# A change to a kernel

A Trainium2 kernel in raw Bass. Each change is traced through the code before it is run; then its result is given, and at the end why.

## The inputs

From the reference program:

~~~python
kernel_name = 'mk_seq_postln_d1_jaxref_r4_756a73'
_drawn_inputs = setup_inputs
def setup_inputs(seed: int=0):
    np.random.seed(seed)
    _w = jnp.asarray
    def _L0_attn_setup():
        import jax, jax.numpy as jnp
        from jax import lax
        import numpy as np
        DIM = 256
        HEADS = 16
        B, N = (2, 512)
        def sn_dense(x, W, u, sigma_param):
            v = lax.stop_gradient(W @ u)
            v = lax.stop_gradient(v / jnp.linalg.norm(v, ord=2))
            u2 = lax.stop_gradient(W.T @ v)
            u2 = lax.stop_gradient(u2 / jnp.linalg.norm(u2, ord=2))
            sigma = jnp.einsum('c,cd,d->', v, W, u2)
            return x @ (sigma_param[0] / sigma * W)
        key = jax.random.key(seed)
        ks = jax.random.split(key, 5)
        std = 0.1
        batch = jax.random.normal(ks[0], (B, N, DIM), dtype=jnp.float32)
        W_qkv = jax.random.normal(ks[1], (DIM, 3 * DIM), dtype=jnp.float32) * std
        W_proj = jax.random.normal(ks[2], (DIM, DIM), dtype=jnp.float32) * std
        u_qkv = jax.random.normal(ks[3], (3 * DIM,), dtype=jnp.float32)
        u_qkv = u_qkv / jnp.linalg.norm(u_qkv)
        u_proj = jax.random.normal(ks[4], (DIM,), dtype=jnp.float32)
        u_proj = u_proj / jnp.linalg.norm(u_proj)
        sigma_qkv = jnp.ones((1,), dtype=jnp.float32)
        sigma_proj = jnp.ones((1,), dtype=jnp.float32)
        return {'batch': batch, 'W_qkv': W_qkv, 'u_qkv': u_qkv, 'sigma_qkv': sigma_qkv, 'W_proj': W_proj, 'u_proj': u_proj, 'sigma_proj': sigma_proj}
    _L0_attn_in = _L0_attn_setup()
    def _L0_ffn_setup():
        import jax, jax.numpy as jnp
        import numpy as np
        FP8_MAX = 448.0
        key = jax.random.key(seed)
        k_x, k_w, k_b = jax.random.split(key, 3)
        B, S, IN, OUT = (4, 2048, 256, 256)
        x = jax.random.normal(k_x, (B, S, IN), dtype=jnp.float32)
        w_fp32 = jax.random.normal(k_w, (OUT, IN), dtype=jnp.float32)
        weight_fp8 = w_fp32.astype(jnp.float8_e4m3fn).astype(jnp.float32)
        bias = jax.random.normal(k_b, (OUT,), dtype=jnp.float32)
        input_scale = jnp.ones((1,), dtype=jnp.float32)
        weight_scale = jnp.ones((1,), dtype=jnp.float32)
        return {'x': x, 'weight_fp8': weight_fp8, 'bias': bias, 'input_scale': input_scale, 'weight_scale': weight_scale}
    _L0_ffn_in = _L0_ffn_setup()
    _d = {'L0_attn_batch': _L0_attn_in['batch'], 'L0_attn_W_qkv': _L0_attn_in['W_qkv'], 'L0_attn_u_qkv': _L0_attn_in['u_qkv'], 'L0_attn_sigma_qkv': _L0_attn_in['sigma_qkv'], 'L0_attn_W_proj': _L0_attn_in['W_proj'], 'L0_attn_u_proj': _L0_attn_in['u_proj'], 'L0_attn_sigma_proj': _L0_attn_in['sigma_proj'], 'L0_ffn_weight_fp8': _L0_ffn_in['weight_fp8'], 'L0_ffn_bias': _L0_ffn_in['bias'], 'L0_ffn_input_scale': _L0_ffn_in['input_scale'], 'L0_ffn_weight_scale': _L0_ffn_in['weight_scale']}
    _x0 = _d['L0_attn_batch']
    _d['L0_attn_batch'] = jax.random.normal(jax.random.fold_in(jax.random.key(seed), 1), (16, 1024, 256), dtype=_x0.dtype)
    del _x0
    return _d
def setup_inputs(seed=0):
    import zlib
    import numpy as np
    out = dict(_drawn_inputs(seed))
    spreads = {}
    factors = {}
    for name, (base, spread) in spreads.items():
        noise = np.random.default_rng([zlib.crc32(name.encode()), seed]).standard_normal(out[name].shape)
        drawn = base * np.exp(spread * noise) if base else spread * noise
        out[name] = jnp.asarray(drawn.astype(out[name].dtype))
    for name, factor in factors.items():
        out[name] = (out[name] * factor).astype(out[name].dtype)
    return out
~~~

## The kernel

This version passes the check below. Parts that the changes do not touch are left out, as marked.

~~~python
import concourse.bass as bass
from concourse import mybir
from contextlib import ExitStack
FP32 = mybir.dt.float32
BF16 = mybir.dt.bfloat16
U32 = mybir.dt.uint32
ALU = mybir.AluOpType
ACT = mybir.ActivationFunctionType
AX = mybir.AxisListType
P = 128
NB, N, D = 16, 1024, 256
H, HD = 16, 16
HG = 4
NG = H // HG
GD = HG * HD
HALF = 512
NT = N // P
HT = HALF // P
KC = D // P
SCALE = float(HD) ** -0.5
# ... lines 21 to 27 left out
ROWS = len(Q_PARTS) * HD
STACK = ROWS + 3
class Memory:
    def __init__(self, nc, ctx):
        self.nc, self.ctx = nc, ctx
    def sb(self, name, shape, dt=FP32):
        return self.ctx.enter_context(self.nc.sbuf_tensor(name, shape, dt))
    def ps(self, name, shape, dt=FP32):
        return self.ctx.enter_context(self.nc.psum_tensor(name, shape, dt))
    def sem(self, name):
        return self.ctx.enter_context(self.nc.semaphore(name))
def wait_apart(eng, passed, sem, value):
    eng.wait_ge(sem, value)
    eng.sem_inc(passed, 1)
def wait_past(eng, sem, value):
    if not isinstance(value, int) or value > 0:
        eng.wait_ge(sem, value)
def weights_block(nc, mem, W, A):
    with ExitStack() as ctx:
# ... lines 47 to 68 left out
        t_qkv = m.ps("t_qkv", [P, 2, HALF])
        t_proj = m.ps("t_proj", [P, HALF])
        n_ps = m.ps("n_ps", [P, HALF])
        ffn_ps = m.ps("ffn_ps", [P, KC, D])
        loaded = m.sem("w_loaded")
# ... lines 74 to 84 left out
        with nc.Block() as block:
            @block.sync
            def _(sp):
                for c in range(KC):
                    rows = slice(c * P, (c + 1) * P)
                    sp.dma_start(qkv_raw[:, c, :], A["W_qkv"][rows, :]).then_inc(loaded, 16)
                    sp.dma_start(proj_raw[:, c, :], A["W_proj"][rows, :]).then_inc(loaded, 16)
                    sp.dma_start(ffn_raw[:, c, :], A["weight"][rows, :]).then_inc(loaded, 16)
                sp.dma_start(u_qkv[:], A["u_qkv"].partition_broadcast(P)).then_inc(loaded, 16)
                sp.dma_start(u_proj[:], A["u_proj"].partition_broadcast(P)).then_inc(loaded, 16)
                for i, name in enumerate(("sigma_qkv", "sigma_proj", "input_scale", "weight_scale")):
                    sp.dma_start(scal[:, i:i + 1], A[name].partition_broadcast(P)).then_inc(loaded, 16)
                sp.dma_start(bias_row[:], A["bias"].partition_broadcast(1)).then_inc(loaded, 16)
                sp.wait_ge(parts_ready, 1)
                sp.wait_ge(consts, 4)
                for i in range(3):
                    sp.dma_start(W["bias3"][i:i + 1, :], bias_parts[0:1, i, :]).then_inc(bias_placed, 16)
                sp.wait_ge(bias_placed, 48)
            @block.gpsimd
            def _(pool):
                pool.memset(W["ident"][:], 0.0).then_inc(const_step, 1)
# ... lines 106 to 109 left out
                for mat in (W["ident"], W["ident_b"]):
# ... lines 111 to 123 left out
            def _(pe):
                pe.wait_ge(consts, 1)
                pe.wait_ge(loaded, 16 * loads)
                for o in range(KC):
                    for c in range(KC):
                        last = nc.tensor.transpose(ffn_ps[:, c, o * P:(o + 1) * P],
                                                   ffn_raw[:, o, c * P:(c + 1) * P], W["ident"][:])
# ... lines 131 to 145 left out
            def _(dve):
# ... lines 147 to 152 left out
                dve.wait_ge(loaded, 16 * loads)
                for i, (raw, u, n) in enumerate(((qkv_raw, u_qkv, 3 * D), (proj_raw, u_proj, D))):
                    for c in range(KC):
                        step(nc.vector.tensor_tensor_reduce(
                            out=product[:, 0:n], in0=raw[:, c, :], in1=u[:], scale=1.0, scalar=0.0,
                            op0=ALU.mult, op1=ALU.add, accum_out=wu[:, i, c:c + 1]))
                for i in range(2):
                    for c in range(KC):
                        nc.vector.tensor_copy(wu_wide[:, i, c, :], wu[:, i, c:c + 1].to_broadcast([P, P]))
                nc.vector.tensor_tensor(wu_sq[:], wu[:], wu[:], ALU.mult).then_inc(wu_ready, 1)
                dve.wait_ge(ffn_t_ready, 1)
                step(nc.vector.tensor_scalar(ffn_t[:], ffn_ps[:], scal[:, 3:4], scal[:, 2:3], ALU.mult, ALU.mult))
# ... lines 165 to 173 left out
                nc.vector.reciprocal(W["inv_input_scale"][:], scal[:, 2:3])
# ... lines 175 to 179 left out
                step(nc.vector.tensor_tensor_reduce(
                    out=product[:, 0:3 * D], in0=wtwu[:, 0:3 * D], in1=wtwu[:, 0:3 * D], scale=1.0, scalar=0.0,
                    op0=ALU.mult, op1=ALU.add, accum_out=norms[:, 0:1]))
                step(nc.vector.tensor_tensor_reduce(
                    out=product[:, 0:D], in0=wtwu[:, 3 * D:4 * D], in1=wtwu[:, 3 * D:4 * D], scale=1.0, scalar=0.0,
                    op0=ALU.mult, op1=ALU.add, accum_out=norms[:, 1:2]))
                step(nc.vector.reciprocal(ratio[:], norms[:, 0:2]))
                nc.vector.tensor_tensor(ratio[:], ratio[:], norms[:, 2:4], ALU.mult).then_inc(ratio_ready, 1)
                dve.wait_ge(root_ready, 1)
                step(nc.vector.tensor_tensor(coef[:], coef[:], scal[:, 0:2], ALU.mult))
                for c in range(KC):
                    for part in range(2):
                        nc.vector.tensor_scalar(
                            W["qk"][:, c, :, part * GD:(part + 1) * GD],
                            qkv_raw[:, c, part * D:(part + 1) * D].rearrange("p (g d) -> p g d", g=NG),
                            coef[:, 0:1], None, ALU.mult)
                    nc.vector.tensor_scalar(W["v"][:, c, :], qkv_raw[:, c, 2 * D:3 * D], coef[:, 0:1], None, ALU.mult)
                    nc.vector.tensor_scalar(W["proj"][:, c, :], proj_raw[:, c, :], coef[:, 1:2], None, ALU.mult)
def project_block(nc, W, A, S, nb):
    with ExitStack() as ctx:
        m = Memory(nc, ctx)
        x_in = [m.sb(f"p_x{h}", [P, HT, D]) for h in range(2)]
        x_t = [m.sb(f"p_xt{h}", [P, KC, HALF]) for h in range(2)]
        parts = [m.sb(f"p_parts{h}", [P, 3, NG, HALF], BF16) for h in range(2)]
        left = [m.sb(f"p_left{i}", [P, HALF]) for i in range(2)]
        v_out = [m.sb(f"p_v{h}", [P, NG, HT, GD]) for h in range(2)]
        xt_ps = [m.ps(f"p_xtp{c}", [P, HALF]) for c in range(KC)]
        qk_ps = [m.ps(f"p_qkp{i}", [P, HALF]) for i in range(2)]
        v_ps = [m.ps(f"p_vp{i}", [P, HT // 2, D]) for i in range(2)]
# ... lines 209 to 221 left out
        with nc.Block() as block:
            @block.sync
            def _(sp):
                def load(b, h):
                    rows = A["x"][bass.ds(b * N + h * HALF, HALF), :]
                    sp.dma_start(x_in[h][:], rows.rearrange("(t p) d -> p t d", p=P)).then_inc(x_loaded[h], 16)
                def store(n, b, h):
                    cols = slice(h * HALF, (h + 1) * HALF)
                    sp.wait_ge(lo_ready, NG * (n + 1))
                    for part in range(3):
                        sp.dma_start(S["qk"][bass.ds(b, 1), :, part, :, cols].rearrange("a g r n -> r (a g) n"),
                                     parts[h][:, part]).then_inc(stored[h], 16)
                    sp.wait_ge(v_copied, 2 * n + 2)
                    sp.dma_start(
                        S["v"][bass.ds(b, 1), :, :, h * HT * GD:(h + 1) * HT * GD].rearrange("a g p n -> p (a g) n"),
                        v_out[h][:].rearrange("p g t d -> p g (t d)")).then_inc(stored[h], 16)
                for h in range(2):
                    sp.sem_inc(stored[h], 16)
                    load(0, h)
                with sp.Fori(0, nb - 1) as b:
                    for h in range(2):
                        sp.wait_ge(xt_ready, KC * (2 * b + h + 1))
                        load(b + 1, h)
                        store(2 * b + h, b, h)
                for h in range(2):
                    store(2 * nb - 2 + h, nb - 1, h)
                for h in range(2):
                    sp.wait_ge(stored[h], stores * nb + 16)
            @block.tensor
            def _(pe):
                def transpose_x(n, b, h):
                    pe.wait_ge(x_loaded[h], 16 * (b + 1))
                    for c in range(KC):
                        wait_past(pe, (xt_by_act, xt_by_dve)[c], n)
                        for t in range(HT):
                            last = nc.tensor.transpose(xt_ps[c][:, t * P:(t + 1) * P],
                                                       x_in[h][:, t, c * P:(c + 1) * P], W["ident"][:])
# ... lines 259 to 280 left out
                with pe.Fori(1, nb - 1) as b:
                    for h in range(2):
                        half(2 * b + h, b, h)
                half(2 * nb - 2, nb - 1, 0)
                half(2 * nb - 1, nb - 1, 1, last_half=True)
            def over_halves(eng, half):
                for h in range(2):
                    half(h, 0, h)
                with eng.Fori(1, nb) as b:
# ... lines 290 to 292 left out
            def _(act):
                def copy_xt(n, h):
                    act.wait_ge(xt_ready, KC * n + 1)
                    wait_past(act, v_copied, 2 * (n - 1))
                    nc.scalar.activation(x_t[h][:, 0, :], xt_ps[0][:], ACT.Copy).then_inc(xt_by_act, 1)
                def half(n, b, h):
                    copy_xt(n, h)
                    wait_past(act, stored[h], stores * b + 16)
                    for g in range(NG):
                        act.wait_ge(qk_ready, NG * n + g + 1)
                        nc.scalar.activation(parts[h][:, 0, g, :], qk_ps[g % 2][:], ACT.Copy).then_inc(hi_ready, 1)
                        act.wait_ge(left_ready, NG * n + g + 1)
                        nc.scalar.activation(parts[h][:, 1, g, :], left[g % 2][:], ACT.Copy).then_inc(mid_ready, 1)
                over_halves(act, half)
            @block.vector
            def _(dve):
                def half(n, b, h):
                    dve.wait_ge(xt_ready, KC * n + 2)
                    nc.vector.tensor_copy(x_t[h][:, 1, :], xt_ps[1][:]).then_inc(xt_by_dve, 1)
                    if not isinstance(n, int) or n > 0:
# ... lines 313 to 326 left out
                copy_v(2 * nb - 1, nb - 1, 1)
# ... lines 328 to 335 left out
                over_halves(pool, half)
STEPS = [(c, kt) for c in range(2) for kt in range(HT * (c + 1))]
NS = len(STEPS)
FIRST = {c: STEPS.index((c, 0)) for c in range(2)}
# ... lines 340 to 345 stand in the diff
    c, kt = STEPS[s]
    return kt >= HT * c
N_DIAG = sum(diagonal(s) for s in range(NS))
def diag_index(s):
    return sum(diagonal(i) for i in range(s))
def step_columns(s):
    c, kt = STEPS[s]
    first = max(c * HALF, kt * P)
    return first, (c + 1) * HALF - first
def maxima_jobs():
    out = []
    for qt in range(NT):
        keys = (qt + 1) * P
# ... lines 359 to 380 stand in the diff
            out.append(("split", e[1], 0, e[3]))
        if e[0] == "max" and e[2] == len(MAXIMA) - 1:
# ... lines 383 to 389 stand in the diff
    jobs_spent = steps_spent = 0
    out = [("begin", u, 0)]
    def lay_jobs():
        nonlocal jobs_spent
# ... lines 394 to 401 stand in the diff
                out.append((kind, u + du, x))
    for s in range(NS):
        if s == SPREAD_AT:
            out.append(("spread", u, 0))
        for pair in range(2):
            out.append(("scores", u, s, pair))
            steps_spent += step_columns(s)[1]
            lay_jobs()
        if s >= LAG or not first:
            behind = (s - LAG) % NS
# ... lines 412 to 417 stand in the diff
    return out
def attend_block(nc, W, S, nb):
    loops = nb - 1
    with ExitStack() as ctx:
        m = Memory(nc, ctx)
        q_stack = [m.sb(f"a_q{i}", [P, HG, N], BF16) for i in range(NG)]
        k_stack = [m.sb(f"a_k{i}", [P, HG, N], BF16) for i in range(NG)]
        v_in = [m.sb(f"a_vin{i}", [P, NT, GD]) for i in range(2)]
        v_ones = [m.sb(f"a_v{i}", [P, NT, HG, 2 * HD]) for i in range(2)]
        probs = [m.sb(f"a_probs{i}", [P, HG, HALF]) for i in range(PROBS)]
        neg_max = m.sb("a_neg_max", [P, NT, HG])
        neg_part = m.sb("a_neg_part", [P, 2, HT, HG])
        neg_left = m.sb("a_neg_left", [P, 2, HT, HG])
# ... lines 431 to 438 stand in the diff
        stack_loaded = [m.sem(f"a_stack_loaded{i}") for i in range(NG)]
        v_loaded = [m.sem(f"a_v_loaded{i}") for i in range(2)]
        scores_ready = m.sem("a_scores_ready")
        exp_done = m.sem("a_exp_done")
        causal_done = m.sem("a_causal_done")
        values_done = m.sem("a_values_done")
        evacuated = m.sem("a_evacuated")
        ring_full = m.sem("a_ring_full")
        ring_free = m.sem("a_ring_free")
        maxima_ready = m.sem("a_maxima_ready")
# ... lines 449 to 455 stand in the diff
        v_ones_ready = m.sem("a_v_ones_ready")
        stack_load = 16 * (len(Q_PARTS) + len(K_PARTS))
        shift_load = 16 * HG
        prologue = [("begin", -1, 0), ("spread", -1, 0)]
        prologue += [("max", 0, i) for i in range(MAXIMA_HALF + 3)] + [("shift", 0, 0)]
        prologue += [("max", 0, i) for i in range(MAXIMA_HALF + 3, len(MAXIMA))]
        prologue += group_events(0, first=True)
# ... lines 463 to 469 stand in the diff
        assert at_next - at_loop == NG * JOBS and NG * JOBS % RING == 0
        def run(eng, handle):
            for e in prologue:
                handle(e, 0)
            with eng.Fori(0, loops) as it:
                for e in body:
                    handle(e, it)
            for e in epilogue:
                handle(e, loops)
        with nc.Block() as block:
            @block.sync
            def _(sp):
                def load_group(u, it):
                    b, g, buf = it + u // NG, u % NG, u % NG
                    for r in range(len(Q_PARTS)):
                        rows = slice(r * HD, (r + 1) * HD)
                        for stack, part, first in ((k_stack, K_PARTS[r], GD), (q_stack, Q_PARTS[r], 0)):
                            src = S["qk"][bass.ds(b, 1), g, part, first:first + GD, :]
                            sp.dma_start(stack[buf][rows, :, :], src.rearrange("a (h d) n -> (a d) h n", h=HG)
                                         ).then_inc(stack_loaded[buf], 16)
                    if u >= 2 or not isinstance(it, int) or it > 0:
                        sp.wait_ge(v_spread, NG * it + u - 1)
                    src = S["v"][bass.ds(b, 1), g].rearrange("a p n -> (a p) n")
                    sp.dma_start(v_in[u % 2][:].rearrange("p t d -> p (t d)"), src).then_inc(v_loaded[u % 2], 16)
                def handle(e, it):
                    kind, u, x = e[:3]
                    if kind == "begin":
# ... lines 497 to 500 left out
                        elif not (isinstance(it, int) and it == loops and ahead >= NG):
                            if isinstance(it, int) and it == 0 and u < 1:
                                load_group(ahead, it)
                            else:
                                sp.wait_ge(scores_ready, 2 * NS * (NG * it + u - 1) + 1)
                                load_group(ahead, it)
                    if kind == "shift":
                        sp.wait_ge(ring_free, NG * JOBS * it + e[3] + 1)
# ... lines 509 to 522 stand in the diff
                    kind, u, x = e[:3]
                    group = NG * it + u
                    buf = u % NG
                    start_of_all = isinstance(it, int) and it == 0 and u == 0
                    if kind == "scores":
                        s, pair = x, e[3]
                        first, cols = step_columns(s)
                        c, kt = STEPS[s]
                        if isinstance(it, int) and it == 0 and s == 0 and pair == 0:
                            pe.wait_ge(k_ones_ready, NG)
                            pe.wait_ge(v_ones_ready, 1)
                        if kt == 0 and pair == 0:
                            pe.wait_ge(shift_loaded[c], shift_load * (group + 1))
                        if not (start_of_all and s == 0):
                            pe.wait_ge(exp_done, 2 * NS * group + 2 * s + pair - 1)
                        for i in range(2):
                            h = 2 * pair + i
                            last = nc.tensor.matmul(s_ps[pair][:, i, 0:cols],
                                                    k_stack[buf][0:STACK, h, kt * P:(kt + 1) * P],
                                                    q_stack[buf][0:STACK, h, first:first + cols],
                                                    start=True, stop=True)
                        last.then_inc(scores_ready, 1)
                    if kind == "values":
                        s = x
                        c, kt = STEPS[s]
                        first, cols = step_columns(s)
                        if s == 0:
                            pe.wait_ge(v_spread, group + 1)
                        if kt == 0 and not (start_of_all and c == 0):
                            pe.wait_ge(evacuated, 2 * group + c)
                        pe.wait_ge(exp_done, 2 * NS * group + 2 * s + 2)
                        if diagonal(s):
                            pe.wait_ge(causal_done, N_DIAG * group + diag_index(s) + 1)
                        at = first - c * HALF
                        for h in range(HG):
                            last = nc.tensor.matmul(pv_ps[32 * h:32 * h + 32, at:at + cols],
# ... lines 559 to 565 stand in the diff
                            pe.wait_ge(ring_free, number - RING + 1)
                    if kind == "max":
                        if x == 0:
                            pe.wait_ge(stack_loaded[buf], stack_load * (it + u // NG + 1))
                        qt, h0, heads, k0, n = MAXIMA[x]
                        for h in range(heads):
                            masked = k0 + n == (qt + 1) * P
                            last = nc.tensor.matmul(bank[:, h * n:(h + 1) * n],
                                                    q_stack[buf][0:ROWS, h0 + h, qt * P:(qt + 1) * P],
                                                    k_stack[buf][0:ROWS, h0 + h, k0:k0 + n],
                                                    start=True, stop=not masked)
                            if masked:
                                last = nc.tensor.matmul(bank[:, (h + 1) * n - P:(h + 1) * n], W["ident_b"][:],
                                                        W["causal"][:], start=False, stop=True)
                        last.then_inc(ring_full, 1)
                    if kind == "shift":
                        pe.wait_ge(split_step, 4 * (2 * group + x + 1))
                        for t in range(HT):
                            last = nc.tensor.transpose(bank[:].bitcast(BF16)[0:3 * HG, t * P:(t + 1) * P],
# ... lines 585 to 596 stand in the diff
                def handle(e, it):
                    kind, u, x = e[:3]
                    group = NG * it + u
                    start_of_all = isinstance(it, int) and it == 0 and u == 0
                    if kind == "scores":
                        s, pair = x, e[3]
                        _, cols = step_columns(s)
                        act.wait_ge(scores_ready, 2 * NS * group + 2 * s + pair + 1)
                        if pair == 0 and not (start_of_all and s < PROBS):
                            act.wait_ge(values_done, NS * group + s - PROBS + 1)
                        nc.scalar.activation(probs[s % PROBS][:, 2 * pair:2 * pair + 2, 0:cols],
                                             s_ps[pair][:, :, 0:cols], ACT.Exp, scale=SCALE).then_inc(exp_done, 1)
                    if kind == "evacuate":
# ... lines 610 to 616 stand in the diff
                                         W["ones_b"][ROWS:STACK, 0:1].unsqueeze(2).to_broadcast([3, HG, N]),
                                         ACT.Copy).then_inc(k_ones_ready, 1)
                run(act, handle)
            @block.vector
            def _(dve):
                def handle(e, it):
# ... lines 623 to 629 stand in the diff
                    if kind == "max":
                        qt, h0, heads, k0, n = MAXIMA[x]
                        if qt == 0 and not start_of_all:
                            dve.wait_ge(split_step, 4 * (2 * group - 1))
                        heads_of = slice(h0, h0 + heads)
                        to = neg_max[:, qt, heads_of] if qt < HT else neg_part[:, k0 // HALF, qt - HT, heads_of]
                        nc.vector.tensor_reduce(to, bank[:, 0:heads * n].rearrange("p (h k) -> p h k", h=heads),
                                                AX.X, ALU.max, negate=True).then_inc(ring_free, 1)
                        if x == len(MAXIMA) - 1:
                            if not start_of_all:
                                dve.wait_ge(split_step, 4 * 2 * group)
                            dve.wait_ge(ring_free, number + 1)
                            nc.vector.tensor_tensor(neg_max[:, HT:NT, :], neg_part[:, 0], neg_part[:, 1],
                                                    ALU.min).then_inc(maxima_ready, 1)
                    if kind == "shift":
                        if not start_of_all:
# ... lines 646 to 661 stand in the diff
            @block.gpsimd
            def _(pool):
                def handle(e, it):
                    kind, u, x = e[:3]
                    group = NG * it + u
                    start_of_all = isinstance(it, int) and it == 0 and u == 0
                    if kind == "spread" and not (isinstance(it, int) and it == loops and u == NG - 1):
                        if not (isinstance(it, int) and it == 0 and u < 1):
                            pool.wait_ge(values_done, NS * group)
                        wait_apart(pool, passed, v_loaded[(u + 1) % 2], 16 * (NG // 2 * it + (u + 1) // 2 + 1))
                        nc.gpsimd.tensor_copy(v_ones[(u + 1) % 2][:, :, :, 0:HD],
                                              v_in[(u + 1) % 2][:].rearrange("p t (h d) -> p t h d", h=HG)
                                              ).then_inc(v_spread, 1)
                    if kind == "scores" and e[3] == 1 and diagonal(x):
                        wait_apart(pool, passed, exp_done, 2 * NS * group + 2 * x + 2)
                        block_ = probs[x % PROBS][:, :, 0:P]
                        nc.gpsimd.affine_select(out=block_, in_=block_, compare_op=ALU.is_ge, fill=0.0, base=0,
                                                pattern=[[0, HG], [1, P]], channel_multiplier=-1
                                                ).then_inc(causal_done, 1)
                    if kind == "split":
                        steps = 4 * (2 * group + x)
                        if not start_of_all:
                            pool.wait_ge(shift_loaded[x], shift_load * group)
                        if x == 0:
                            wait_apart(pool, passed, ring_free, NG * JOBS * it + e[3] + 1)
                        else:
                            wait_apart(pool, passed, maxima_ready, group + 1)
                        tiles = slice(x * HT, (x + 1) * HT)
                        part = [shift[:, tiles, :, i] for i in range(3)]
                        nc.gpsimd.tensor_copy(part[0], neg_max[:, tiles]).then_inc(split_step, 1)
                        pool.wait_ge(split_step, steps + 1)
                        nc.gpsimd.tensor_tensor(neg_left[:, x], neg_max[:, tiles], part[0],
                                                ALU.subtract).then_inc(split_step, 1)
                        wait_apart(pool, passed, split_step, steps + 2)
# ... lines 696 to 710 stand in the diff
        x1 = [m.sb(f"f_x1{h}", [P, HT, D]) for h in two]
        scaled = [m.sb(f"f_scaled{h}", [P, HT, D]) for h in two]
        clipped = [m.sb(f"f_clipped{h}", [P, HT, D]) for h in two]
        power = m.sb("f_power", [P, HT, D])
        magic = [m.sb(f"f_magic{h}", [P, HT, D]) for h in two]
        shifted = m.sb("f_shifted", [P, HT, D])
        x_q = [m.sb(f"f_xq{h}", [P, HT, D], BF16) for h in two]
        x_qt = [m.sb(f"f_xqt{h}", [P, KC, HALF], BF16) for h in two]
        y2 = [m.sb(f"f_y2{h}", [P, HT, D]) for h in two]
        result = [m.sb(f"f_result{h}", [P, HT, D]) for h in two]
        stats = [m.sb(f"f_stats{i}", [P, HT, 6]) for i in two]
        mean_var = [m.sb(f"f_mv{i}", [P, HT, 2]) for i in two]
        var_eps = [m.sb(f"f_ve{i}", [P, HT]) for i in two]
# ... lines 724 to 737 stand in the diff
        mv_ready = [m.sem(f"f_mv_ready{i}") for i in two]
        eps_added = [m.sem(f"f_eps_added{i}") for i in two]
        rstd_ready = [m.sem(f"f_rstd_ready{i}") for i in two]
        x1_ready = m.sem("f_x1_ready")
        scaled_ready = m.sem("f_scaled_ready")
# ... lines 743 to 751 left out
        offset_ready = [m.sem(f"f_offset_ready{i}") for i in two]
        result_ready = m.sem("f_result_ready")
        stored = [m.sem(f"f_stored{h}") for h in two]
        def run(eng, parts):
            most = 3
            def turn(b, h):
                for ahead, function in parts:
                    n = 2 * b + h + ahead
                    if not isinstance(n, int) or 0 <= n < 2 * nb:
                        function(n, b + (h + ahead) // 2, (h + ahead) % 2)
            for i in range(-most, 2):
                turn(i // 2, i % 2)
            with eng.Fori(1, nb - 2) as b:
                for h in two:
                    turn(b, h)
            for i in range(2 * nb - 4, 2 * nb + 1):
                turn(i // 2, i % 2)
        with nc.Block() as block:
            @block.sync
            def _(sp):
                def load(n, b, h):
# ... lines 773 to 794 stand in the diff
                                                    W["proj"][:, c, :], start=c == 0, stop=c == KC - 1)
                    last.then_inc(proj_ready, 1)
                def transpose_rounded(n, b, h):
                    wait_past(pe, qt_copied, n)
# ... lines 799 to 804 left out
                def linear(n, b, h):
                    wait_past(pe, y2_ready, n)
                    pe.wait_ge(qt_copied, n + 1)
                    for t in range(HT):
                        nc.tensor.matmul(ffn_ps[:, t, :], W["ones_b"][:], W["bias3"][:], start=True, stop=False)
                        for c in range(KC):
                            for part in range(3):
                                last = nc.tensor.matmul(ffn_ps[:, t, :], x_qt[h][:, c, t * P:(t + 1) * P],
# ... lines 813 to 826 stand in the diff
                    for t in range(HT):
                        last = nc.scalar.activation(x1[h][:, t, :], y1[h][:, t, :], ACT.Identity,
                                                    scale=rstd[0][:, t:t + 1], bias=offset[0][:, t:t + 1])
                    last.then_inc(x1_ready, 1)
                def scale_input(n, b, h):
                    act.wait_ge(x1_ready, n + 1)
                    wait_past(act, clipped_ready, n - 1)
                    nc.scalar.activation(scaled[h][:], x1[h][:], ACT.Copy, scale=W["inv_input_scale"][:, 0:1]
                                         ).then_inc(scaled_ready, 1)
                def copy_rounded(n, b, h):
                    act.wait_ge(qt_ready, n + 1)
                    nc.scalar.activation(x_qt[h][:], q_ps[:], ACT.Copy).then_inc(qt_copied, 1)
                def second_normalise(n, b, h):
                    act.wait_ge(offset_ready[1], n + 1)
                    act.wait_ge(stored[h], 16 * b + 16)
                    for t in range(HT):
                        last = nc.scalar.activation(result[h][:, t, :], y2[h][:, t, :], ACT.Identity,
                                                    scale=rstd[1][:, t:t + 1], bias=offset[1][:, t:t + 1])
                    last.then_inc(result_ready, 1)
# ... lines 846 to 852 stand in the diff
            @block.vector
            def _(dve):
                def row_stats(y, i, n):
                    for t in range(HT):
# ... lines 857 to 870 left out
                def add_attention(n, b, h):
                    dve.wait_ge(proj_ready, n + 1)
                    wait_past(dve, x1_ready, n - 1)
                    nc.vector.tensor_tensor(y1[h][:], proj_ps[:], x_in[h][:], ALU.add).then_inc(y1_ready, 1)
                def find_magic(n, b, h):
# ... lines 876 to 883 left out
                    nc.vector.tensor_scalar(magic[h][:], power[:], ROUND_TO_4_BITS, FP8_MIN_NORMAL * ROUND_TO_4_BITS,
                                            ALU.mult, ALU.max).then_inc(magic_ready, 1)
# ... lines 886 to 889 left out
                for h in two:
                    dve.sem_inc(stored[h], 16)
                run(dve, [(-1, add_linear), (-1, second_stats), (2, add_attention), (1, find_magic),
                          (2, first_stats)])
            @block.gpsimd
            def _(pool):
                def norm(i, n, used):
# ... lines 897 to 900 left out
                    nc.gpsimd.tensor_tensor(neg_mean[i][:], mean_var[i][:, :, 0], W["minus_one"][:], ALU.mult
# ... lines 902 to 906 left out
                    nc.gpsimd.tensor_tensor(offset[i][:], neg_mean[i][:], rstd[i][:], ALU.mult
# ... lines 908 to 920 left out
                run(pool, [(1, first_norm), (0, take_magic), (-1, second_norm), (1, add_magic)])
def layer_program(nc, x, W_qkv, u_qkv, sigma_qkv, W_proj, u_proj, sigma_proj, weight, bias, input_scale,
                  weight_scale, result, nb=NB):
    A = {"x": x.rearrange("b n d -> (b n) d"), "W_qkv": W_qkv, "u_qkv": u_qkv, "sigma_qkv": sigma_qkv,
         "W_proj": W_proj, "u_proj": u_proj, "sigma_proj": sigma_proj, "weight": weight, "bias": bias,
         "input_scale": input_scale, "weight_scale": weight_scale,
         "result": result.rearrange("b n d -> (b n) d")}
# ... lines 928 to 934 stand in the diff
        W = {
            "qk": m.sb("w_qk", [P, KC, NG, P]),
            "v": m.sb("w_v", [P, KC, D]),
            "proj": m.sb("w_proj", [P, KC, D]),
# ... lines 939 to 941 left out
            "ident": m.sb("w_ident", [P, P]),
# ... lines 943 to 950 left out
        project_block(nc, W, A, S, nb)
        attend_block(nc, W, S, nb)
        finish_block(nc, W, A, S, nb)
# ... lines 954 to 956 left out
def kernel(**inputs):
# ... lines 958 to 962 left out
    for name in INPUTS:
        a = np.ascontiguousarray(inputs[name])
        arrays[name] = a
        args.append(nc.dram_tensor(name, a.shape, mybir.dt.from_np(a.dtype), kind="ExternalInput").ap())
    args.append(nc.dram_tensor("result", [NB, N, D], FP32, kind="ExternalOutput").ap())
# ... lines 968 to 970 left out
~~~

## The check

Each version is built for the chip and then run in the instruction-level simulator with its race detector on. The run must end, and the outputs must be finite and agree with the reference within bounds. A version can fail by a data race, a semaphore race, a deadlock, NaN or inf, wrong values, a read of memory that it has not written, or a refusal by the build. The simulator fills memory that was never written with NaN and refuses most reads of bytes that still belong to an earlier tile.

## Change 1, to the kernel above

~~~diff
--- before.py
+++ after.py
@@ -340,6 +340,7 @@
 LAST = {c: FIRST[c] + HT * (c + 1) - 1 for c in range(2)}
 PROBS = 4
 LAG = 2
+DIVIDE_AFTER = 2
 SPREAD_AT = 5
 RING = 3
 def diagonal(s):
@@ -359,22 +360,22 @@
         for k0 in range(0, keys, HALF):
             n = min(HALF, keys - k0)
             per = min(HG, HALF // n)
+            if k0 and per == 2:
+                per = 1
             out += [(qt, h, per, k0, n) for h in range(0, HG, per)]
     return out
 MAXIMA = maxima_jobs()
 MAXIMA_HALF = sum(qt < HT for qt, *_ in MAXIMA)
 def job_list():
     out = [("max", 1, i) for i in range(len(MAXIMA))]
-    out.insert(23, ("out", 0, 0))
     out.insert(MAXIMA_HALF + 3, ("shift", 1, 0))
-    out.insert(10, ("out", -1, 1))
     out.insert(3, ("shift", 0, 1))
     return out
 JOBS = len(job_list())
 def number_jobs(events, start):
     out = []
     for e in events:
-        if e[0] in ("max", "shift", "out"):
+        if e[0] in ("max", "shift"):
             e, start = e + (start,), start + 1
         out.append(e)
         if e[0] == "max" and e[2] == MAXIMA_HALF - 1:
@@ -383,7 +384,7 @@
             out.append(("split", e[1], 1, e[3]))
     return out, start
 def group_events(u, first=False, last=False):
-    cost = {"max": lambda i: MAXIMA[i][2] * MAXIMA[i][4] + 64, "out": lambda c: 700, "shift": lambda c: 350}
+    cost = {"max": lambda i: MAXIMA[i][2] * MAXIMA[i][4] + 64, "shift": lambda c: 350}
     todo = job_list()
     jobs_cost = sum(cost[kind](x) for kind, _, x in todo)
     steps_cost = sum(3 * step_columns(s)[1] for s in range(NS))
@@ -394,8 +395,6 @@
         while todo and jobs_spent * steps_cost <= steps_spent * jobs_cost:
             kind, du, x = todo[0]
             missing = (du < 0 and first) or (du > 0 and last)
-            if kind == "out" and not missing and ("evacuate", u + du, x) not in out:
-                break
             todo.pop(0)
             jobs_spent += cost[kind](x)
             if not missing:
@@ -412,6 +411,9 @@
             du = 0 if s >= LAG else -1
             out.append(("values", u + du, behind))
             out += [("evacuate", u + du, c) for c in range(2) if behind == LAST[c]]
+        divisible = s - LAG - DIVIDE_AFTER
+        if divisible >= 0 or not first:
+            out += [("divide", u if divisible >= 0 else u - 1, c) for c in range(2) if divisible % NS == LAST[c]]
         steps_spent += step_columns(s)[1]
     steps_spent = steps_cost + 1
     lay_jobs()
@@ -431,8 +433,9 @@
         shift = m.sb("a_shift", [P, NT, HG, 3], BF16)
         shift_t = [m.sb(f"a_shift_t{c}", [HG * 3, HALF], BF16) for c in range(2)]
         out_t = [m.sb(f"a_out_t{c}", [P, HALF]) for c in range(2)]
-        inv_sum = [m.sb(f"a_inv{c}", [P, HT, HG]) for c in range(2)]
-        out_n = [m.sb(f"a_out_n{c}", [P, HT, HG, HD]) for c in range(2)]
+        sums = [m.sb(f"a_sums{c}", [P, HALF]) for c in range(2)]
+        inv_sums = [m.sb(f"a_inv_sums{c}", [P, HALF]) for c in range(2)]
+        out_n = [m.sb(f"a_out_n{c}", [P, HALF]) for c in range(2)]
         s_ps = [m.ps(f"a_s{i}", [P, 2, HALF]) for i in range(2)]
         pv_ps = m.ps("a_pv", [P, HALF])
         ring = [m.ps(f"a_ring{i}", [P, HALF]) for i in range(RING)]
@@ -449,7 +452,10 @@
         split_step = m.sem("a_split_step")
         shift_loaded = [m.sem(f"a_shift_loaded{c}") for c in range(2)]
         v_spread = m.sem("a_v_spread")
-        inv_ready = m.sem("a_inv_ready")
+        sums_moved = [m.sem(f"a_sums_moved{c}") for c in range(2)]
+        sums_ones = m.sem("a_sums_ones")
+        inverted = m.sem("a_inverted")
+        divided = m.sem("a_divided")
         out_stored = [m.sem(f"a_out_stored{c}") for c in range(2)]
         passed = m.sem("a_passed")
         k_ones_ready = m.sem("a_k_ones_ready")
@@ -463,7 +469,7 @@
         body = [e for u in range(1, NG + 1) for e in group_events(u)]
         epilogue = [e for u in range(1, NG) for e in group_events(u, last=u == NG - 1)]
         epilogue += [("values", NG - 1, s) for s in range(NS - LAG, NS)]
-        epilogue += [("evacuate", NG - 1, 1), ("out", NG - 1, 1)]
+        epilogue += [("evacuate", NG - 1, 1), ("divide", NG - 1, 1)]
         prologue, at_loop = number_jobs(prologue, 0)
         body, at_next = number_jobs(body, at_loop)
         epilogue, _ = number_jobs(epilogue, at_loop)
@@ -509,14 +515,26 @@
                         for h in range(HG):
                             sp.dma_start(q_stack[u % NG][ROWS:STACK, h, x * HALF:(x + 1) * HALF],
                                          shift_t[x][3 * h:3 * h + 3, :]).then_inc(shift_loaded[x], 16)
-                    if kind == "out":
-                        sp.wait_ge(ring_free, NG * JOBS * it + e[3] + 1)
+                    group = NG * it + u
+                    if kind == "evacuate":
+                        sp.wait_ge(evacuated, 2 * group + x + 1)
+                        if not (isinstance(it, int) and it == 0 and u == 0):
+                            sp.wait_ge(divided, 2 * group + x)
+                        elif x == 0:
+                            sp.wait_ge(sums_ones, 1)
+                        for h in range(HG):
+                            sp.dma_start(sums[x][32 * h:32 * h + HD, :],
+                                         out_t[x][32 * h + HD:32 * h + 2 * HD, :]).then_inc(sums_moved[x], 16)
+                    if kind == "divide":
+                        sp.wait_ge(divided, 2 * group + x + 2)
                         b, g = it + u // NG, u % NG
-                        dst = S["out"][bass.ds(b, 1), x, :, :, g * GD:(g + 1) * GD].rearrange("a p t n -> (a p) t n")
-                        sp.dma_start(dst, out_n[x][:].rearrange("p t h d -> p t (h d)")).then_inc(out_stored[x], 16)
+                        for h in range(HG):
+                            row = g * GD + h * HD
+                            dst = S["out"][bass.ds(b, 1), x, row:row + HD, :].rearrange("a d n -> (a d) n")
+                            sp.dma_start(dst, out_n[x][32 * h:32 * h + HD, :]).then_inc(out_stored[x], 16)
                 run(sp, handle)
                 for c in range(2):
-                    sp.wait_ge(out_stored[c], 16 * NG * nb + 16)
+                    sp.wait_ge(out_stored[c], 16 * HG * NG * nb + 16)
             @block.tensor
             def _(pe):
                 def handle(e, it):
@@ -559,7 +577,7 @@
                                                     v_ones[u % 2][:, kt, h, :], probs[s % PROBS][:, h, 0:cols],
                                                     start=kt == 0, stop=s == LAST[c])
                         last.then_inc(values_done, 1)
-                    if kind in ("max", "shift", "out"):
+                    if kind in ("max", "shift"):
                         number = NG * JOBS * it + e[3]
                         bank = ring[e[3] % RING]
                         if not (isinstance(number, int) and number < RING):
@@ -585,12 +603,6 @@
                                                        shift[:, x * HT + t, :, :].rearrange("p h k -> p (h k)"),
                                                        W["ident_b"][:])
                         last.then_inc(ring_full, 1)
-                    if kind == "out":
-                        pe.wait_ge(evacuated, 2 * group + x + 1)
-                        for t in range(HT):
-                            last = nc.tensor.transpose(bank[:, t * P:(t + 1) * P], out_t[x][:, t * P:(t + 1) * P],
-                                                       W["ident"][:])
-                        last.then_inc(ring_full, 1)
                 run(pe, handle)
             @block.scalar
             def _(act):
@@ -610,7 +622,7 @@
                         c = x
                         act.wait_ge(values_done, NS * group + LAST[c] + 1)
                         if not start_of_all:
-                            act.wait_ge(inv_ready, 2 * group + c)
+                            act.wait_ge(divided, 2 * group + c)
                         nc.scalar.activation(out_t[c][:], pv_ps[:], ACT.Copy).then_inc(evacuated, 1)
                 for i in range(NG):
                     nc.scalar.activation(k_stack[i][ROWS:STACK, :, :],
@@ -623,7 +635,7 @@
                     kind, u, x = e[:3]
                     group = NG * it + u
                     start_of_all = isinstance(it, int) and it == 0 and u == 0
-                    if kind in ("max", "shift", "out"):
+                    if kind in ("max", "shift"):
                         number = NG * JOBS * it + e[3]
                         bank = ring[e[3] % RING]
                         dve.wait_ge(ring_full, number + 1)
@@ -646,16 +658,10 @@
                             dve.wait_ge(shift_loaded[x], shift_load * group)
                         nc.vector.tensor_copy(shift_t[x][:], bank[:].bitcast(BF16)[0:3 * HG, 0:HALF]
                                               ).then_inc(ring_free, 1)
-                    if kind == "out":
-                        view = bank[:].rearrange("p (t h d) -> p t h d", t=HT, h=HG)
-                        nc.vector.reciprocal(inv_sum[x][:], view[:, :, :, HD]).then_inc(inv_ready, 1)
-                        if not start_of_all:
-                            dve.wait_ge(out_stored[x], 16 * group + 16)
-                        dve.wait_ge(inv_ready, 2 * group + x + 2)
-                        nc.vector.tensor_tensor(out_n[x][:], view[:, :, :, 0:HD],
-                                                inv_sum[x][:].unsqueeze(3).to_broadcast([P, HT, HG, HD]),
-                                                ALU.mult).then_inc(ring_free, 1)
-                dve.sem_inc(inv_ready, 1)
+                    if kind == "divide":
+                        dve.wait_ge(sums_moved[x], 16 * HG * (group + 1))
+                        nc.vector.reciprocal(inv_sums[x][:], sums[x][:]).then_inc(inverted, 1)
+                dve.sem_inc(divided, 1)
                 for c in range(2):
                     dve.sem_inc(out_stored[c], 16)
                 run(dve, handle)
@@ -696,15 +702,23 @@
                         nc.gpsimd.tensor_copy(part[1], neg_left[:, x]).then_inc(split_step, 1)
                         pool.wait_ge(split_step, steps + 3)
                         nc.gpsimd.tensor_tensor(part[2], neg_left[:, x], part[1], ALU.subtract).then_inc(split_step, 1)
+                    if kind == "divide":
+                        if not start_of_all:
+                            pool.wait_ge(out_stored[x], 16 * HG * group + 16)
+                        pool.wait_ge(inverted, 2 * group + x + 1)
+                        nc.gpsimd.tensor_tensor(out_n[x][:], out_t[x][:], inv_sums[x][:], ALU.mult
+                                                ).then_inc(divided, 1)
                 for i in range(2):
                     last = nc.gpsimd.memset(v_ones[i][:, :, :, HD:2 * HD], 1.0)
                 last.then_inc(v_ones_ready, 1)
+                for c in range(2):
+                    last = nc.gpsimd.memset(sums[c][:], 1.0)
+                last.then_inc(sums_ones, 1)
                 run(pool, handle)
 def finish_block(nc, W, A, S, nb):
     with ExitStack() as ctx:
         m = Memory(nc, ctx)
         two = range(2)
-        o_in = [m.sb(f"f_o{h}", [P, HT, D]) for h in two]
         x_in = [m.sb(f"f_x{h}", [P, HT, D]) for h in two]
         o_t = [m.sb(f"f_ot{h}", [P, KC, HALF]) for h in two]
         y1 = [m.sb(f"f_y1{h}", [P, HT, D]) for h in two]
@@ -724,14 +738,11 @@
         rstd = [m.sb(f"f_rstd{i}", [P, HT]) for i in two]
         neg_mean = [m.sb(f"f_neg_mean{i}", [P, HT]) for i in two]
         offset = [m.sb(f"f_offset{i}", [P, HT]) for i in two]
-        o_ps = [m.ps(f"f_ops{c}", [P, HALF]) for c in range(KC)]
         proj_ps = m.ps("f_projps", [P, HT, D])
         q_ps = m.ps("f_qps", [P, KC, HALF], BF16)
         ffn_ps = m.ps("f_ffnps", [P, HT, D])
         passed = m.sem("f_passed")
         loaded = [m.sem(f"f_loaded{h}") for h in two]
-        ot_ready = m.sem("f_ot_ready")
-        ot_copied = m.sem("f_ot_copied")
         proj_ready = m.sem("f_proj_ready")
         y1_ready = m.sem("f_y1_ready")
         stats_ready = [m.sem(f"f_stats_ready{i}") for i in two]
@@ -773,22 +784,14 @@
                     wait_past(sp, y1_ready, n - 1)
                     src = A["x"][bass.ds(b * N + h * HALF, HALF), :]
                     sp.dma_start(x_in[h][:], src.rearrange("(t p) d -> p t d", p=P)).then_inc(loaded[h], 16)
-                    src = S["out"][bass.ds(b, 1), h].rearrange("a p t d -> (a p) t d")
-                    sp.dma_start(o_in[h][:], src).then_inc(loaded[h], 16)
+                    src = S["out"][bass.ds(b, 1), h].rearrange("a (c p) n -> (a p) c n", p=P)
+                    sp.dma_start(o_t[h][:], src).then_inc(loaded[h], 16)
                 run(sp, [(3, load)])
             @block.tensor
             def _(pe):
-                def transpose_output(n, b, h):
-                    pe.wait_ge(loaded[h], 32 * (b + 1))
-                    wait_past(pe, ot_copied, KC * n)
-                    for c in range(KC):
-                        for t in range(HT):
-                            last = nc.tensor.transpose(o_ps[c][:, t * P:(t + 1) * P],
-                                                       o_in[h][:, t, c * P:(c + 1) * P], W["ident"][:])
-                        last.then_inc(ot_ready, 1)
                 def project(n, b, h):
                     wait_past(pe, y1_ready, n)
-                    pe.wait_ge(ot_copied, KC * (n + 1))
+                    pe.wait_ge(loaded[h], 32 * (b + 1))
                     for t in range(HT):
                         for c in range(KC):
                             last = nc.tensor.matmul(proj_ps[:, t, :], o_t[h][:, c, t * P:(t + 1) * P],
@@ -813,14 +816,9 @@
                                                         W["ffn"][:, part, c, :], start=False,
                                                         stop=(c, part) == (KC - 1, 2))
                     last.then_inc(ffn_ready, 1)
-                run(pe, [(2, project), (0, transpose_rounded), (3, transpose_output), (0, linear)])
+                run(pe, [(2, project), (0, transpose_rounded), (0, linear)])
             @block.scalar
             def _(act):
-                def copy_output(n, b, h):
-                    wait_past(act, proj_ready, n - 1)
-                    for c in range(KC):
-                        act.wait_ge(ot_ready, KC * n + c + 1)
-                        nc.scalar.activation(o_t[h][:, c, :], o_ps[c][:], ACT.Copy).then_inc(ot_copied, 1)
                 def first_normalise(n, b, h):
                     act.wait_ge(offset_ready[0], n + 1)
                     wait_past(act, y2_ready, n - 1)
@@ -846,7 +844,7 @@
                     act.wait_ge(result_ready, n + 1)
                     dst = A["result"][bass.ds(b * N + h * HALF, HALF), :]
                     act.dma_start(dst.rearrange("(t p) d -> p t d", p=P), result[h][:]).then_inc(stored[h], 16)
-                run(act, [(1, first_normalise), (1, scale_input), (0, copy_rounded), (3, copy_output),
+                run(act, [(1, first_normalise), (1, scale_input), (0, copy_rounded),
                           (-1, second_normalise)])
                 for h in two:
                     act.wait_ge(stored[h], 16 * nb + 16)
@@ -928,7 +926,7 @@
     S = {
         "qk": nc.dram_tensor("scratch_qk", [nb, NG, 3, P, N], BF16, kind="Internal").ap(),
         "v": nc.dram_tensor("scratch_v", [nb, NG, P, NT * GD], FP32, kind="Internal").ap(),
-        "out": nc.dram_tensor("scratch_out", [nb, 2, P, HT, D], FP32, kind="Internal").ap(),
+        "out": nc.dram_tensor("scratch_out", [nb, 2, D, HALF], FP32, kind="Internal").ap(),
     }
     with ExitStack() as ctx:
         m = Memory(nc, ctx)
~~~

### Trace

1. The hunks, in order.
 - Constants: `DIVIDE_AFTER = 2`.
 - `maxima_jobs`: the k0>0 pieces with `per == 2` become `per = 1`. `job_list`, `number_jobs` and the costs lose "out".
 - `group_events`: emits "divide" events.
 - Buffers: `sums`, `inv_sums` and `out_n`, each two of [128, 512] fp32, with `inv_sum` gone.
 - Semaphores: `sums_moved[2]`, `sums_ones`, `inverted` and `divided` replace `inv_ready`.
 - Epilogue: ends in "divide".
 - SP: evacuate moves sums across partitions, divide stores to DRAM, and the final wait grows.
 - PE, ACT, DVE: the "out" transpose is dropped, ACT waits on `divided`, DVE only inverts.
 - Pool: multiplies, and memsets `sums`.
 - Finish block: `o_in`, `o_ps`, `ot_ready` and `ot_copied` go, and `o_t` is loaded directly.
 - `scratch_out` becomes [nb, 2, D, HALF].

2. Does the job count still suit the ring? The maxima are qt0: 1, qt1: 2, qt2: 4, qt3: 4 (MAXIMA_HALF 11), qt4: 4+1, qt5: 4+4 (formerly 4+2), qt6: 8, qt7: 8. The sum is 40, formerly 38. JOBS = 40+2 = 42, formerly 38+4 = 42. NG*JOBS = 168, which 3 divides, so the assert holds. The prologue numbers 40+1+42 = 83 jobs, and body bank `e[3] % RING` stays the same bank on every trip. The new qt5 pieces write `bank[:, 0:256]` for one head and `neg_part[:, 1, 1, h]`, so all four heads are covered.

3. Is `("shift", 0, 1)` laid before scores s=4, which wait on `shift_loaded[1]`? Step columns sum to 4608, so steps_cost = 13824. Jobs cost 20992+700 = 21692. The three first maxima cost 1728. At s=1, pair 0, steps_spent is 512*3+384 = 1920, which allows 3013, so the shift is laid there. `split(u+1,0)` follows max 10, and its shift comes after max 13.

4. Order of evacuate and divide. LAST is 3 and 11. `evacuate(u,0)` falls at s=5, `divide(u,0)` at s=7 (7-4 = 3), `evacuate(u-1,1)` at s=1 and `divide(u-1,1)` at s=3 (-1 mod 12 = 11). The divides therefore run (0,0), (0,1), (1,0), and so on. Group 0 skips the negative one through `not first`, and the epilogue closes (NG-1,1). None is missing or doubled.

5. Counts of `divided`. DVE gives 1 at the start; divide (g,c) brings it to 2g+c+2.
 - ACT's evacuate waits for 2g+c, which is divide (g-1,c), the last reader of `out_t[c]`.
 - SP's move waits for the same value, so `sums[c]` has been read by the earlier reciprocal.
 - SP's store waits for 2g+x+2, its own divide.
 - In the loop's first trip `evacuate` u=0, x=1 has a symbolic `it`, so it waits for ≥1, met by DVE's initial increment.
 Could Pool's increment come before DVE's `sem_inc`? Pool needs `inverted`, which DVE raises only after that `sem_inc` in its own stream. The increments are ordered.

6. Counts of the DMA semaphores. Four moves add 64 per group and DVE waits `16 * HG * (group + 1)`. The next group's moves are gated by `divided`, so increments of two groups never mix. `out_stored` starts at 16. Pool waits 64g+16, all stores of the group before. Those stores follow a divide, hence DVE's initial 16. The final wait is 16*4*4*16+16 = 4112, the exact total. The Trainium skill's DMA page says only the full increment means the data landed, and each wait here is for a full sum.

7. Who writes what is read first? The reciprocal reads all 128 rows of `sums`. Rows 32h..32h+15 come from the moves and the rest from the memset to 1.0. Pool's last memset raises `sums_ones`; SP waits for it at group 0, x=0, and x=1 comes later on SP. Memset, move, reciprocal form a chain. The source rows 32h+16..32h+31 of `out_t` hold the row sum 16 times, because `v_ones[..., HD:2*HD]` is 1.0. The product in rows 32h..32h+15 is output over sum; the unused rows hold the sum itself, finite. Every query keeps its diagonal key, so no sum is zero by masking.

8. Overwrites. `inv_sums[x]` is rewritten after `sums_moved`, whose DMA followed `divided` 2g+x, so Pool has finished the former read. `out_n[x]` is guarded by `out_stored`; the skip at `start_of_all` covers only its first write. `out_t` is guarded on ACT as in step 5, and its DMA read precedes the divide by `sums_moved` then `inverted`.

9. Can SP, now waiting in the middle of the list, deadlock? All engines walk one event list. The new waits point to the same or an earlier event: SP's move waits for ACT in the same event; divide runs DVE, Pool, SP without a cycle; evacuate (g,x) needs divide (g-1,x), three events earlier in step 4's order. The shift DMAs that PE needs are at s=1, ahead of s=4. No wait points forward.

10. Legality and space. Pool's operands are all SBUF, and both inputs start at partition 0. The SBUF-to-SBUF moves may cross partitions as DMAs. Growth is about 10 KiB in a block near 130 KiB plus weights. PSUM shrinks in the finish block.

11. DRAM layout. The store goes to row g*64+h*16+d, columns are tokens of the half. `a (c p) n -> (a p) c n` gives partition p, chunk c = channel c*128+p, the layout `w_proj` rows use; it is the same form as the `a (h d) n -> (a d) h n` in the stack load, with a of size 1. `o_t[h][:, c, t*P:...]` is then lhsT for tokens t*128.. as before.

12. Finish block, waits removed with `transpose_output` and `copy_output`. `project` now waits `loaded[h]` ≥ 32*(b+1), both DMAs of that half. `o_t[h]` is rewritten by load n after `y1_ready` ≥ n-1, meaning add_attention(n-2), which waited `proj_ready` n-1, so project(n-2) has read it. n=2 waits for 1; n=0 and 1 need none. `x_in` reaches DVE through `proj_ready`. `x_qt` rests on PE order: `qt_ready` for n follows linear(n-1), and the tensor page says matmuls complete in program order. That did not use the removed waits. The attend block's final SP waits precede finish's reads of `S["out"]`.

13. Weighing. No fault was found. The riskiest access is the move into `sums[x]` while an older reciprocal may still read it; `sp.wait_ge(divided, 2 * group + x)` closes it. Next is the direct load into `o_t`, closed by `wait_past(sp, y1_ready, n - 1)`. Residual risk lies in how the detector treats the seeded `divided`, incremented by two engines. The forecast is that the version passes.

Verdict before the run: it passes the check (chance of passing: 88 in 100).

### Result

The version passed the check.

## Why change 1 passed

A near version deadlocked:

~~~text
DeadlockException: Deadlock detected!
simulate(): machine quiescent with 7 timeline(s) still parked — deadlock:
  Core 0: SP waits for PL, PL waits for SP.
  The program has branches, so an instruction said to be still to come may never run.
  Core 0: SP is stuck at I-8505 (FusedRegOps, just before kernel.py:533): a_divided (Sem147) is 2 and must be >= 5. PL I-6692 (TensorTensor, kernel.py:708) would add 1, but comes 1 instruction after I-8606, where PL is stuck; 14 more instructions would add to it.
[cut]
~~~

From that version to this one:

~~~diff
--- before.py
+++ after.py
@@ -412,6 +412,7 @@
             out.append(("values", u + du, behind))
             out += [("evacuate", u + du, c) for c in range(2) if behind == LAST[c]]
-            out += [("divide", u + du, c) for c in range(2) if (behind - DIVIDE_AFTER) % NS == LAST[c]
-                    and (s >= LAG + DIVIDE_AFTER or not first)]
+        divisible = s - LAG - DIVIDE_AFTER
+        if divisible >= 0 or not first:
+            out += [("divide", u if divisible >= 0 else u - 1, c) for c in range(2) if divisible % NS == LAST[c]]
         steps_spent += step_columns(s)[1]
     steps_spent = steps_cost + 1
~~~

The change holds because each divide names the group whose sums were evacuated. The riskiest case is c=1: `evacuate` falls at s=1 and the divide at s=3, where the loop already stands in group u but the half belongs to u-1. `("divide", u if divisible >= 0 else u - 1, c)` covers this: at s=3, `divisible` is -1, so u-1 is named, and `divisible % NS` is 11, `LAST[1]`.

The near version reused `u + du`. At s=3, `du` is already 0, since `s >= LAG`, so it emitted divide (u,1) before `evacuate` of (u,1), and (0,1) was never divided. With group 1, x=1, `sp.wait_ge(divided, 2 * group + x + 2)` asks for 5. That is the message's "a_divided (Sem147) is 2 and must be >= 5": DVE's initial 1 plus divide (0,0). Pool likely sits at its wait for `out_stored[1]` to reach 80, while only DVE's 16 is there; the 64 from group 0's stores never come. The message prints SP and Pool waiting for each other. DVE's wait for 128 on `sums_moved[1]` could not be met either, since group 1's second evacuate comes later on the stuck SP. The rule comes from the code and the message.

The trace in hindsight. The forecast was right. Step 4 decided it: `divide(u-1,1)` at s=3 (-1 mod 12 = 11) is exactly the label the near version got wrong, and step 9 turned that order into "no wait points forward". The recounts agree: 40 maxima, 42 jobs, 83 prologue jobs, costs 13824 and 21692, 4112 for the last wait. Step 12's remark on `qt_ready` rests partly on left-out lines of `transpose_rounded`. The result settles step 13's doubt about `divided` being raised by two engines, as far as the simulator goes; a chip was not run.

To carry over. When a stage is delayed further down a software-pipelined event list, recompute its own group offset from its own lag, and check at the wrap-around step that its label matches the event that produces its input.
